# A change to a kernel

A Trainium2 kernel in Tile. Each change is traced through the code before it is run; then its result is given, and at the end why.

## The inputs

From the reference program:

~~~python
kernel_name = 'mk_perceiver_d2_seqx_r4_5b85a5'
~~~

The reference program's inputs, by name, type and shape:

~~~text
x: float32 [64, 64, 256]
ctx_1024: float32 [64, 256, 256]
mask_BxS2_ik0: int32 [64, 256]
L0_xattn_Wq: float32 [256, 256]
L0_xattn_bq: float32 [256]
L0_xattn_Wk: float32 [256, 256]
L0_xattn_bk: float32 [256]
L0_xattn_Wv: float32 [256, 256]
L0_xattn_bv: float32 [256]
L0_xattn_Wo: float32 [256, 256]
L0_xattn_bo: float32 [256]
L0_attn_context: float32 [2, 512, 192]
L0_attn_Wq: float32 [256, 1024]
L0_attn_Wk: float32 [192, 1024]
L0_attn_Wv: float32 [192, 1024]
L0_attn_Wout: float32 [1024, 256]
L0_attn_bout: float32 [256]
L0_ffn_ew: float32 [6, 3]
L0_ffn_act_w: float32 [6]
L0_ffn_We: float32 [20, 256, 256]
L0_ffn_be: float32 [20, 256]
L0_ffn_Wq: float32 [6, 256, 256]
L0_ffn_Wk: float32 [6, 256, 256]
L0_ffn_Wv: float32 [6, 256, 256]
L0_ffn_Wo: float32 [6, 256, 256]
L0_ffn_ln_g: float32 [256]
L0_ffn_ln_b: float32 [256]
L1_attn_A: float32 [16]
L1_attn_W_b: float32 [16, 256]
L1_attn_b_b: float32 [16]
L1_attn_W_c: float32 [256, 16]
L1_attn_b_c: float32 [256]
L1_attn_D: float32 [256]
L1_attn_W_t: float32 [1, 256]
L1_attn_b_t: float32 [1]
L1_attn_W_o: float32 [256, 256]
L1_attn_b_o: float32 [256]
L1_ffn_W_fc: float32 [1024, 256]
L1_ffn_b_fc: float32 [1024]
L1_ffn_A_fc: float32 [16, 256]
L1_ffn_B_fc: float32 [1024, 16]
L1_ffn_W_proj: float32 [256, 1024]
L1_ffn_b_proj: float32 [256]
L1_ffn_A_proj: float32 [16, 1024]
L1_ffn_B_proj: float32 [256, 16]
~~~

## The kernel

This version passes the check below. Parts that the changes do not touch are left out, as marked.

~~~python
import math
from contextlib import ExitStack
import concourse.bass as bass
import concourse.tile as tile
from concourse import mybir
from concourse.masks import make_identity
from concourse._compat import with_exitstack
class Event:
    def __init__(self):
        self.t = None
class Res:
    def __init__(self, n):
        self.free = [0.0] * n
class Thread:
    def __init__(self, gen, prio):
        self.gen, self.prio, self.ready, self.src, self.req, self.done = gen, prio, 0.0, None, None, Event()
class Sched:
    ENGINES = ("PE", "ACT", "DVE", "POOL", "Q")
    OF = {"PE": "PE", "ACT": "ACT", "DVE": "DVE", "POOL": "POOL", "Q": "Q", "A": "ACT"}
# ... lines 20 to 22 left out
        self.dma = self.dge = 0.0
# ... lines 24 to 34 left out
    def spawn(self, gen, prio=None):
        th = Thread(gen, self.n if prio is None else prio)
        self.n += 1
        if self.cur is not None:
            th.ready, th.src = self.cur.ready, self.cur.src
        self.threads.append(th)
        self._step(th)
        return th
    def curprio(self):
        return self.cur.prio
    def rel(self, r):
        r.free.append(self.cur.ready)
    def delay(self, ns):
        self.cur.ready += ns
    def set(self, ev):
        ev.t = self.cur.ready
    def _step(self, th, val=None):
        prev, self.cur = self.cur, th
        try:
            th.req = th.gen.send(val)
        except StopIteration:
            th.req = None
            th.done.t = th.ready
            self.threads.remove(th)
        self.cur = prev
    def _grant(self):
        moved = True
        while moved:
            moved = False
            for th in sorted(self.threads, key=lambda t: t.prio):
                r = th.req
                if isinstance(r, Thread):
                    r = r.done
# ... lines 68 to 71 left out
                elif isinstance(r, Event):
# ... lines 73 to 77 left out
                if t > th.ready:
                    th.ready, th.src = t, "DVE"
                self._step(th)
                moved = True
    def run(self):
        while True:
# ... lines 84 to 87 left out
            for th in self.threads:
                r = th.req
# ... lines 90 to 93 left out
                for o in r:
                    t = th.ready + self.lat(th.src, o[0])
# ... lines 96 to 100 left out
                    key = (t, th.prio, t + o[1])
                    if best is None or key < best[0]:
                        best = (key, th, o)
            if best is None:
                raise RuntimeError("deadlock: " + str([(t.prio, t.gen.__name__, t.req) for t in self.threads]))
            (s, _, _), th, o = best
            if isinstance(th.req, list):
                start = lambda o: max(th.ready + self.lat(th.src, o[0]), self.eng[self.OF[o[0]]])
                o = min(th.req, key=lambda o: start(o) + o[1])
# ... lines 110 to 113 left out
            if e in "QA":
# ... lines 115 to 118 left out
                th.ready, th.src = (self.dma + 930 if x else t + 640), None
            else:
                self.eng[e] = s + c
                th.ready, th.src = s + c, e
            self.busy[self.OF[e]] += c if e != "A" else 200
            self.log.append((s, c, e, th.gen.__name__, th.prio))
            self._step(th, e)
F32 = mybir.dt.float32
F32R = mybir.dt.float32r
BF16 = mybir.dt.bfloat16
F16 = mybir.dt.float16
I32 = mybir.dt.int32
AF = mybir.ActivationFunctionType
ALU = mybir.AluOpType
AX = mybir.AxisListType
PSUM = bass.MemoryType.PSUM
LN_EPS = 1e-5
PSCALE = 14.0 * math.log(2.0)
def PE(n, cols=512):
# ... lines 138 to 143 stand in the diff
    return "DVE", 1.042 * n + 66 + 61 * ap
def DVEF(n):
    return "DVE", 0.521 * n + 68
def POOL(n):
    return "POOL", 2.1 * n + 40
def Q(kb=64, wait=True):
    return "Q", 640.0, kb * 2.84, wait
def QT(kb):
    return "Q", 350.0 + kb * 3.5, kb * 3.5, True
class Ctx:
    def __init__(self, tc, es):
        self.tc, self.nc = tc, tc.nc
        self.s = Sched()
        nc = self.nc
        cp = es.enter_context(tc.tile_pool(name="const", bufs=1))
        self.ident = cp.tile([128, 128], F32, name="ident")
        make_identity(nc, self.ident)
# ... lines 161 to 164 left out
    def dma(self, out, in_, eng=None):
        if out.dtype == F32R:
            out = f(out)
        if in_.dtype == F32R:
            in_ = f(in_)
        (eng or self.nc.sync).dma_start(out, in_)
# ... lines 171 to 173 left out
class Buf:
    def __init__(self, k, es, name, bufs, shape, dtype=F32, space=None):
        kw = {"space": space} if space else {}
        self.pool = es.enter_context(k.tc.tile_pool(name=name, bufs=bufs, **kw))
        self.name, self.shape, self.dtype, self.res, self.k = name, shape, dtype, Res(bufs), k
    def get(self):
        yield self.res
        return self.pool.tile(self.shape, self.dtype, name=self.name)
    def on(self, op):
        yield op[0], op[1], self.res
        return self.pool.tile(self.shape, self.dtype, name=self.name)
    def rel(self):
        self.k.s.rel(self.res)
def f(ap):
    return ap.bitcast(F32)
def split_sb(k, hi, lo, src, n):
# ... lines 190 to 192 left out
    k.nc.vector.tensor_tensor(lo, src, f(hi), ALU.subtract)
def split_any(k, hi, lo, src, n):
    if (yield [DVEF(n), ACT(n)]) == "ACT":
        k.nc.scalar.copy(hi, src)
    else:
        k.nc.vector.tensor_copy(hi, src)
    w = yield [DVE(n), POOL(n)]
    (k.nc.vector if w == "DVE" else k.nc.gpsimd).tensor_tensor(lo, src, f(hi), ALU.subtract)
def split_ps(k, hi, lo, ps, n, bias=None, scale=None):
    nc = k.nc
    ap = bias is not None or scale is not None
    hf = f(hi) if hi.dtype == F32R else hi
    yield ACT(n, ap)
    if bias is not None:
        nc.scalar.activation(hi, ps, AF.Identity, bias=bias)
    elif scale is not None:
        nc.scalar.activation(hi, ps, AF.Copy, scale=scale)
    else:
        nc.scalar.copy(hi, ps)
    yield DVE(n, ap)
    if bias is not None:
        nc.vector.scalar_tensor_tensor(lo, ps, bias, hf, ALU.add, ALU.subtract)
    elif scale is not None:
        nc.vector.scalar_tensor_tensor(lo, ps, scale, hf, ALU.mult, ALU.subtract)
    else:
        nc.vector.tensor_tensor(lo, ps, hf, ALU.subtract)
def mm3(k, out, lhs, rhs, start=True, stop=True):
    n = len(lhs)
    for i, ((ah, al), (bh, bl)) in enumerate(zip(lhs, rhs)):
        k.nc.tensor.matmul(out, ah, bh, start=start and i == 0, stop=False)
        k.nc.tensor.matmul(out, ah, bl, start=False, stop=False)
        k.nc.tensor.matmul(out, al, bh, start=False, stop=stop and i == n - 1)
def layernorm(k, pool, xn, x, n):
# ... lines 226 to 233 left out
    yield "POOL", 800
    nc.gpsimd.tensor_scalar(rs, mv[:, :, 1], LN_EPS, None, ALU.add)
    nc.gpsimd.tensor_tensor(rs, rs, k.mhalf[:, :n], ALU.pow)
    for t in range(n):
        yield "DVE", 323
        nc.vector.tensor_scalar(xn[:, t], x[:, t], mv[:, t, 0:1], rs[:, t:t + 1], ALU.subtract, ALU.mult)
def transpose_split(k, b1, hi, lo, src, n):
    for c in range(2):
        ps = (yield from b1.on(PE(n, 128)))[:, :n * 128]
        for t in range(n):
            k.nc.tensor.transpose(ps[:, t * 128:(t + 1) * 128], src[:, t, c * 128:(c + 1) * 128], k.ident)
        yield from split_ps(k, hi[:, c], lo[:, c], ps, n * 128)
        b1.rel()
def load_wT(k, wp, tp, b1, name, w, n_out, n_in, perm=None):
# ... lines 248 to 260 left out
    for c in range(ni):
        for o0 in range(0, no, 4):
            m = min(4, no - o0)
            ps = yield from b1.on(PE(m, 128))
            for o in range(o0, o0 + m):
                nc.tensor.transpose(ps[:, (o - o0) * 128:(o - o0 + 1) * 128], nat[:, o, c * 128:(c + 1) * 128], k.ident)
            cs = slice(o0 * 128, (o0 + m) * 128)
            yield from split_ps(k, hi[:, c, cs], lo[:, c, cs], ps[:, :m * 128], m * 128)
# ... lines 269 to 285 left out
def load_hl(k, tp, hi, lo, dram, n, scale=None):
# ... lines 287 to 290 left out
    if scale is not None:
        yield DVEF(n)
        k.nc.vector.tensor_scalar(t, t, scale, None, ALU.mult)
    sh = lambda a: a if len(a.shape) == 2 else a.rearrange("p c d -> p (c d)")
    yield from split_sb(k, sh(hi), sh(lo), t, n)
class Ring:
    def __init__(self, tiles):
        self.tiles, self.res = list(tiles), Res(len(tiles))
    def get(self):
        yield self.res
        return self.tiles.pop(0)
    def rel(self, k, t):
        self.tiles.append(t)
        k.s.rel(self.res)
P1 = dict(NB=2,NK=2,xg=2,xn=2,xh=2,qh=1,cn=2,ch=3,kh=1,vr=2,e=5,mx=2,pT=6,o=3,oh=2,xo=3,b1=8,t=4)
def stage1(k, x_in, x_out, ctx, mask, wq, bq, wk, bk, wv, bv, wo, bo, nu=32):
    nc, tc, s = k.nc, k.tc, k.s
    es = ExitStack()
    with es:
        pool = lambda name, bufs, **kw: es.enter_context(tc.tile_pool(name=name, bufs=bufs, **kw))
        wp = pool("s1w", 1)
        b1 = Buf(k, es, "b1", P1["b1"], [128, 512], F32, PSUM)
# ... lines 313 to 373 left out
        with tc.tile_pool(name="s1t", bufs=P1["t"]) as tp:
# ... lines 375 to 399 left out
        vrp = Buf(k, es, "vr", P1["vr"], [128, 2, 8, 32])
        ep = Buf(k, es, "e", P1["e"], [128, 2, 2, 128])
        ptp = Buf(k, es, "pT", P1["pT"], [128, 2, 2, 2, 128], F16)
# ... lines 403 to 406 left out
        sp = pool("s1s", 6)
        psc = wp.tile([128, 1], F32, name="psc")
# ... lines 409 to 414 left out
        left = {}
        def qgroup(g):
# ... lines 417 to 428 left out
            for m in range(2):
                ps = (yield from b1.on(PE(7, 256)))[:, :256]
                ms = slice(m * 128, m * 128 + 128)
                nc.tensor.matmul(ps, W["bq"][:, ms], k.ones[:, :256], start=True, stop=False)
                mm3(k, ps, [(wh[:, c, ms], wl[:, c, ms]) for c in range(2)], [(xh[:, c], xl[:, c]) for c in range(2)], start=False)
                pv = ps.rearrange("p (u b s) -> p u b s", u=2, b=2)
# ... lines 435 to 457 left out
        def values(u, chl):
# ... lines 459 to 463 left out
            for t2 in range(2):
# ... lines 465 to 469 left out
                pv = ps.rearrange("p (t a d) -> p t a d", t=2, d=32)
# ... lines 471 to 483 left out
        def unit(u):
# ... lines 485 to 496 left out
            for m in range(2):
                ps = yield from b1.on(PE(6))
                ms = slice(m * 128, m * 128 + 128)
# ... lines 500 to 519 left out
        def maxima(u, b, j2, mx):
            qs, ks = qst[u % NB], kst[u % NK]
            sc = (yield from b1.on(PE(2, 256))).rearrange("p (j s) -> p j s", j=2)
# ... lines 523 to 527 left out
        def chain(u, b, j2, pt):
            qs, ks = qst[u % NB], kst[u % NK]
            sc = (yield from b1.on(PE(4, 128))).rearrange("p (j c s) -> p j c s", j=2, c=2)
# ... lines 531 to 547 left out
        def half(u, b, h, o):
            vv = vvs[u % NV]
            pts, ths = [], []
# ... lines 551 to 558 left out
            for j in range(4):
                if j == 0:
                    av = (yield from b1.on(op())).rearrange("p (j d) -> p j d", j=4)
# ... lines 562 to 578 left out
        def attend(u):
            yield qready[u]
            yield kready[u]
            mx = sp.tile([128, 16], F32, name="mx")
            ths = [s.spawn(maxima(u, b, j2, mx), prio=s.curprio()) for b in range(2) for j2 in range(4)]
# ... lines 584 to 599 left out
            os, ths = [], []
# ... lines 601 to 641 left out
def stage2(k, x_in, x_out, context, wq, wk, wv, wout, bout, ng=8):
    nc, tc, s = k.nc, k.tc, k.s
    es = ExitStack()
    with es:
        pool = lambda name, bufs, **kw: es.enter_context(tc.tile_pool(name=name, bufs=bufs, **kw))
        wp = pool("s2w", 1)
# ... lines 648 to 654 left out
        with ExitStack() as es2:
            b1 = Buf(k, es2, "b1", 8, [128, 512], F32, PSUM)
            t1 = es2.enter_context(tc.tile_pool(name="s2t1", bufs=1))
            wlp = Buf(k, es2, "wld", 2, [128, 1024])
            cn = t1.tile([128, 8, 192], F32, name="cn")
            cT = t1.tile([128, 2, 2, 1024], F32R, name="cT")
# ... lines 661 to 665 left out
            def ctx_():
# ... lines 667 to 675 left out
                for t2 in range(2):
                    for c, m in parts:
# ... lines 678 to 680 left out
                        cs = slice(512 * t2, 512 * t2 + 512)
                        yield from split_ps(k, cT[:m, 0, c, cs], cT[:m, 1, c, cs], ps[:m], 512)
                        b1.rel()
            def weight(i, nm, w):
                t = wld[nm] = t1.tile([128, 2, 1024], F32, name="w" + nm)
                hl = whl[nm] = wqs if nm == "q" else t1.tile([128, 2, 2, 1024], F32R, name="hl" + nm)
# ... lines 687 to 740 left out
            def project(hi, lo, lhs, rhs, ths, scale):
                for t in ths:
                    yield t
                ps = yield from b1.on(PE(6))
                mm3(k, ps, [cl(*lhs[:1], c, lhs[1]) for c in range(2)], [cl(*rhs[:1], c, rhs[1]) for c in range(2)])
                yield from split_ps(k, hi, lo, ps, 512, scale=scale)
                b1.rel()
            def prep():
# ... lines 749 to 754 left out
                for h in range(8):
                    for n in range(2):
                        ns = slice(512 * n, 512 * n + 512)
                        s.spawn(project(kT[:, h, 0, ns], kT[:, h, 1, ns], (whl["k"], slice(h * 128, h * 128 + 128)),
                                        (cT, ns), (tc_, tw["k"], ts), ksc))
                for t in range(8):
                    for n in range(2):
                        ns = slice(512 * n, 512 * n + 512)
                        s.spawn(project(vv[:, t, 0, ns], vv[:, t, 1, ns], (cT, slice(t * 128, t * 128 + 128)),
                                        (whl["v"], ns), (tc_, tw["v"], ts), vsc))
            evm = [Event() for _ in range(4)]
            s.spawn(prep())
            s.run()
        b1 = Buf(k, es, "b1", 1, [128, 512], F32, PSUM)
        scp = Buf(k, es, "sc", 2, [128, 1024], F32, PSUM)
        avp = Buf(k, es, "av", 1, [128, 512], F32, PSUM)
        acp = Buf(k, es, "acc", 1, [128, 4, 256], F32, PSUM)
        xnp = Buf(k, es, "xn", P2["xn"], [128, 4, 256])
        xhp = Buf(k, es, "xhl", P2["xh"], [128, 2, 2, 512], F32R)
        qp = Buf(k, es, "q", P2["q"], [128, 2, 512], F16)
        ep = Buf(k, es, "e", P2["e"], [128, 1024])
        pp = Buf(k, es, "p", P2["p"], [128, 2, 1024], F16)
        ptp = Buf(k, es, "pT", P2["pT"], [128, 2, 8, 256], F16)
        otp = Buf(k, es, "ot", P2["ot"], [128, 2, 512], F32R)
        xop = Buf(k, es, "xo", P2["xo"], [128, 4, 256])
        sp = pool("s2s", 6)
        xready = [Event() for _ in range(ng)]
        accs, xs, xos = {}, {}, {}
        def norm(g):
# ... lines 784 to 786 left out
            yield from layernorm(k, sp, xn, xn, 4)
# ... lines 788 to 790 left out
            s.set(xready[g])
        def tile_(g, h, qt, q, pT):
            sc = yield from scp.on(PE(6))
            qs = slice(128 * qt, 128 * qt + 128)
            for n in range(2):
                ns = slice(512 * n, 512 * n + 512)
                mm3(k, sc[:, ns], [(q[:, 0, qs], q[:, 1, qs])], [(kT[:, h, 0, ns], kT[:, h, 1, ns])])
            mx = sp.tile([128, 1], F32, name="mx")
            yield DVE(1024)
            nc.vector.tensor_reduce(mx, sc, AX.X, ALU.max, negate=True)
            yield "POOL", 262
            nc.gpsimd.tensor_scalar(mx, mx, esc, None, ALU.mult)
            e = yield from ep.get()
            rs = sp.tile([128, 1], F32, name="rs")
            yield "ACT", 1184
            nc.scalar.activation(e, sc, AF.Exp, bias=mx, scale=esc, accum_out=rs)
            scp.rel()
            yield "DVE", 271
            nc.vector.tensor_scalar(rs, rs, 2.0 ** -14, None, ALU.mult)
            nc.vector.reciprocal(rs, rs)
            p = yield from pp.get()
            yield ACT(1024, 1)
            nc.scalar.activation(p[:, 0], e, AF.Copy, scale=rs)
            yield DVE(1024, 1)
            nc.vector.scalar_tensor_tensor(p[:, 1], e, rs, p[:, 0], ALU.mult, ALU.subtract)
            ep.rel()
            yield QT(512)
            ps = slice(128 * (qt % 2), 128 * (qt % 2) + 128)
            nc.sync.dma_start_transpose(pT.rearrange("p l c q -> p (l c) q")[:, :, ps], p.rearrange("p l s -> p (l s)"))
            pp.rel()
        def head(g, h, prev):
# ... lines 822 to 825 left out
            hs = slice(128 * h, 128 * h + 128)
            mm3(k, ps, [(wqs[:, 0, c, hs], wqs[:, 1, c, hs]) for c in range(2)], [(xhl[:, 0, c], xhl[:, 1, c]) for c in range(2)])
            if h == 7:
                xhp.rel()
            yield from split_ps(k, q[:, 0], q[:, 1], ps, 512, scale=qsc)
            b1.rel()
            yield from attend(g, h, q, prev)
        def attend(g, h, q, prev):
            if h == 7:
                res = s.spawn(residual(g))
            pts, ths = [], []
            for q2 in range(2):
                pT = yield from ptp.get()
                pts.append(pT)
                ths.append([s.spawn(tile_(g, h, 2 * q2 + i, q, pT), prio=s.curprio() + 0.1 * q2) for i in range(2)])
            av = None
            for q2 in range(2):
                for t in ths[q2]:
# ... lines 844 to 846 left out
                if av is None:
                    av = yield from avp.get()
                pT = pts[q2]
                out = av[:, 256 * q2:256 * q2 + 256]
                n = 0
                for a, b in ((0, 0), (0, 1), (1, 0)):
                    for c in range(8):
                        if c % 4 == 0:
                            yield PE16(4, 256)
                        nc.tensor.matmul(out, vv[:, c, b, 128 * h:128 * h + 128], pT[:, a, c], start=n == 0, stop=n == 23)
                        n += 1
                ptp.rel()
            ot = yield from otp.get()
            yield from split_ps(k, ot[:, 0], ot[:, 1], av, 512, scale=vinv)
# ... lines 861 to 869 left out
            for t in range(4):
                ts = slice(128 * t, 128 * t + 128)
                yield PE(3, 256)
                mm3(k, acc[:, t], [(ot[:, 0, ts], ot[:, 1, ts])], [(wos[:, 0, h], wos[:, 1, h])], start=False, stop=h == 7 and t % 2 == 1)
            otp.rel()
            if h == 7:
# ... lines 876 to 878 left out
                nc.vector.tensor_tensor(xo, xo, acc, ALU.add)
# ... lines 880 to 886 left out
            k.dma(xo, x_in[g * 512:(g + 1) * 512].rearrange("(t p) d -> p t d", p=128))
        def main():
            prev = None
            for g in range(ng):
                s.spawn(norm(g), prio=100 * g)
                for h in range(8):
                    prev = s.spawn(head(g, h, prev), prio=100 * g + 10 * h + 1)
            return
            yield
        s.spawn(main())
        s.run()
NODES = 6
EDGES = []
_l = 0
for _c in range(NODES):
    _n = min(_c + 1, 5)
# ... lines 903 to 927 stand in the diff
            nc.sync.dma_start(gb[:, 0], ln_g.unsqueeze(0).to_broadcast([128, 256]))
            nc.sync.dma_start(gb[:, 1], ln_b.unsqueeze(0).to_broadcast([128, 256]))
            bcol = t1.tile([128, 20, 2], F32, name="bcol")
            for c in range(2):
                nc.sync.dma_start(bcol[:, :, c], be[:, 128 * c:128 * c + 128].rearrange("e p -> p e"))
            flat = lambda a: a.rearrange("p c d -> p (c d)")
            def nat(tp, w, n):
                t = tp.tile([128, 2, 256], F32, name="nat" + n)
                yield Q(256)
                k.dma(t, w.rearrange("(c p) d -> p c d", p=128))
                return t
            def col(w, v, out, scale=None, add=None):
                ps = yield from b1.on(("PE", 500))
                for m in range(2):
                    for c in range(2):
                        nc.tensor.matmul(ps[:, 2 * m:2 * m + 1], w[:, c, 128 * m:128 * m + 128], v[:, c:c + 1], start=c == 0, stop=c == 1)
                yield DVE(2)
                pv = ps[:, 0:4].rearrange("p (a b) -> p a b", b=2)[:, :, 0]
                if scale is None:
                    nc.vector.tensor_copy(out, pv)
                elif add is None:
                    nc.vector.tensor_scalar(out, pv, scale, None, ALU.mult)
                else:
                    nc.vector.scalar_tensor_tensor(out, pv, scale, add, ALU.mult, ALU.add)
                b1.rel()
            def prep(c, tp):
                eq, ek, ev = EDGES[c][:3]
                e0, e1, e2, ac = sc[:, 3 * c:3 * c + 1], sc[:, 3 * c + 1:3 * c + 2], sc[:, 3 * c + 2:3 * c + 3], sc[:, 18 + c:19 + c]
                def put(j, ps=None, sb=None, scale=None):
                    o = tp.tile([128, 2, 512], F32R, name="put")
                    if ps is not None:
                        yield from split_ps(k, o[:, 0], o[:, 1], ps, 512, scale=scale)
                        b1.rel()
                    else:
                        t = flat(sb)
                        yield DVEF(512)
                        nc.vector.tensor_scalar(t, t, scale, None, ALU.mult)
# ... lines 965 to 967 left out
                def fold(j, e, w, scale):
# ... lines 969 to 974 left out
                    for m in range(2):
                        for i in range(2):
                            nc.tensor.transpose(ps[:, 256 * m + 128 * i:256 * m + 128 * i + 128], we[:, i, 128 * m:128 * m + 128], k.ident)
                    yield from split_ps(k, flat(eh[:, 0]), flat(eh[:, 1]), ps, 512)
                    b1.rel()
                    for i in range(2):
# ... lines 981 to 984 left out
                        mm3(k, ps[:, 256 * i:256 * i + 256], [(eh[:, 0, m, 128 * i:128 * i + 128], eh[:, 1, m, 128 * i:128 * i + 128]) for m in range(2)],
                            [(xh[:, 0, m], xh[:, 1, m]) for m in range(2)])
                    yield from put(j, ps=ps, scale=scale)
                    return wx, we
                wx, we = yield from fold(1, eq, Wq[c], e0)
                yield from col(wx, bcol[:, eq], bias[:, c, 1], scale=e0)
                yield from put(0, sb=we, scale=e0)
                wx, _ = yield from fold(2, ek, Wk[c], e1)
                yield from col(wx, bcol[:, ek], bias[:, c, 2], scale=e1)
                wx, _ = yield from fold(3, ev, Wv[c], e2)
                bv = tp.tile([128, 2], F32, name="bv")
                yield from col(wx, bcol[:, ev], bv, scale=e2)
# ... lines 997 to 1000 left out
                if c < NODES - 1:
                    yield from col(wo, bv, bias[:, c, 0], scale=ac, add=bq)
                else:
                    ps = yield from b1.on(("PE", 2000))
                    for m in range(2):
                        nc.tensor.matmul(ps[:1, :256], bv[:, m:m + 1], wo[:, m], start=m == 0, stop=m == 1)
                    ber = tp.tile([1, 256], F32, name="ber")
                    yield Q(1)
                    k.dma(ber, be[eq:eq + 1])
                    yield DVE(512)
                    nc.vector.tensor_scalar(ber, ber, e0[:1], None, ALU.mult)
                    nc.vector.scalar_tensor_tensor(ber, ps[:1, :256], ac[:1], ber, ALU.mult, ALU.add)
                    b1.rel()
                    R["row"] = yield from row_hl(k, wp, tp, "brow", ber, 256)
                yield from put(4, sb=wo, scale=ac)
# ... lines 1016 to 1040 stand in the diff
        yp = Buf(k, es, "y", 1, [128, 256])
        sp = pool("s3s", 6)
        flight = Res(P3["S"])
        waves, n = [], 0
        while n < ng:
            m = P3["S"]
            m = min(m, ng - n)
            waves.append(list(range(n, n + m)))
            n += m
        wave_of = {g: w for w, gs in enumerate(waves) for g in gs}
        Wt, Wev, Wleft = {}, {}, {}
        for w, gs in enumerate(waves):
            for c in range(NODES):
                for j in range(5):
                    Wev[w, c, j] = Event()
                    Wleft[w, c, j] = len(gs)
        def weights():
            for w in range(len(waves)):
                for c in range(NODES):
                    for j in (2, 3, 1, 0, 4):
                        t = yield from wb.get()
                        s.delay(2000)
                        yield Q(512)
                        k.dma(t, wdr[c, :, j].rearrange("p l (c d) -> p l c d", c=2))
                        Wt[w, c, j] = t
                        s.set(Wev[w, c, j])
        def wget(g, c, j):
            w = wave_of[g]
            yield Wev[w, c, j]
            return Wt[w, c, j]
        def wdone(g, c, j):
            w = wave_of[g]
            Wleft[w, c, j] -= 1
            if Wleft[w, c, j] == 0:
                wb.rel()
        hl = lambda t, c, cs=slice(None): (t[:, 0, c, cs], t[:, 1, c, cs])
        def sub(g):
            P0 = 10000 * wave_of[g] + 10 * (g - waves[wave_of[g]][0])
            nodes, ready = {}, {c: Event() for c in range(-1, NODES)}
            uses = {c: 0 for c in range(-1, NODES)}
            for c in range(NODES):
                uses[EDGES[c][3]] += 3
                uses[EDGES[c][4]] += 1
# ... lines 1084 to 1119 stand in the diff
                yield started[c]
                yield ready[n]
# ... lines 1122 to 1242 stand in the diff
            yield flight
            t0 = g * 256
            x = yield from xp.get()
            yield Q(256)
            k.dma(x, x_in[t0:t0 + 256].rearrange("(t p) d -> p t d", p=128))
            yield from layernorm(k, sp, x, x, 2)
            nodes[-1] = yield from npool.get()
            yield from transpose_split(k, b1, nodes[-1][:, 0], nodes[-1][:, 1], x, 2)
            xp.rel()
            s.set(ready[-1])
# ... lines 1253 to 1272 stand in the diff
                if c < NODES - 1:
                    nodes[c] = yield from npool.get()
                    for m in range(2):
                        ps = (yield from b1.on(PE(12, 256)))[:, 0:256]
                        ms = slice(128 * m, 128 * m + 128)
                        mm3(k, ps, [hl(w0, q, ms) for q in range(2)] + [hl(w4, q, ms) for q in range(2)],
                            [hl(nodes[n], q) for q in range(2)] + [hl(cT, q) for q in range(2)])
                        yield from split_ps(k, nodes[c][:, 0, m], nodes[c][:, 1, m], ps, 256, bias=bias[:, c, 0, m:m + 1])
                        b1.rel()
                    used(n)
                    ctp.rel()
                    s.set(ready[c])
                else:
                    for p in range(2):
                        ts = slice(128 * p, 128 * p + 128)
                        if p == 0:
# ... lines 1289 to 1293 left out
                        mm3(k, out, [hl(nodes[n], q, ts) for q in range(2)] + [hl(cT, q, ts) for q in range(2)],
                            [hl(w0, q) for q in range(2)] + [hl(w4, q) for q in range(2)], start=False)
                    used(n)
                    ctp.rel()
                wdone(g, c, 0)
                wdone(g, c, 4)
            for p in range(2):
                out = ps[:, 256 * p:256 * p + 256]
                st = sp.tile([128, 6], F32, name="st")
                mv = sp.tile([128, 2], F32, name="mv")
                rs = sp.tile([128, 1], F32, name="rs")
# ... lines 1305 to 1307 left out
                yield "POOL", 900
                nc.gpsimd.tensor_scalar(rs, mv[:, 1:2], 1e-6, None, ALU.add)
# ... lines 1310 to 1315 left out
                nc.vector.tensor_scalar(y, out, mv[:, 0:1], rs, ALU.subtract, ALU.mult)
                yield POOL(256)
                nc.gpsimd.tensor_tensor(y, y, gb[:, 0], ALU.mult)
                yield POOL(256)
                nc.gpsimd.tensor_tensor(xo, xo, gb[:, 1], ALU.add)
                yield POOL(256)
                nc.gpsimd.tensor_tensor(xo, xo, y, ALU.add)
# ... lines 1323 to 1327 left out
        def main():
            s.spawn(weights(), prio=-1)
            for g in range(ng):
                s.spawn(sub(g), prio=10000 * wave_of[g] + 10 * (g - waves[wave_of[g]][0]))
# ... lines 1332 to 1335 left out
P4=dict(tail=2,NX=3,NZ=2,NH=2,xg=4,xn=3,cn=3,cT=2,cv=2,e=3,xT=2,sm=1,g=3)
MAGIC = 12582912.0
def stage4(k, x_in, x_out, ctx, A, W_b, b_b, W_c, b_c, D, W_t, b_t, W_o, b_o,
           W_fc, b_fc, A_fc, B_fc, W_proj, b_proj, A_proj, B_proj, ng=8):
    nc, tc, s = k.nc, k.tc, k.s
    es = ExitStack()
    with es:
        pool = lambda name, bufs, **kw: es.enter_context(tc.tile_pool(name=name, bufs=bufs, **kw))
        wp = pool("s4w", 1)
        b1 = Buf(k, es, "b1", 8, [128, 512], F32, PSUM)
# ... lines 1346 to 1354 left out
        col = lambda v: v.rearrange("(p o) -> p o", o=1)
        with ExitStack() as es2:
            tp = es2.enter_context(tc.tile_pool(name="s4t", bufs=2))
            t1 = es2.enter_context(tc.tile_pool(name="s4t1", bufs=1))
            def ssm():
# ... lines 1360 to 1367 left out
                for d, v in ((dc, D.rearrange("(c p) -> p c", p=128)), (bc, b_c.rearrange("(c p) -> p c", p=128)),
                             (wc, W_c.rearrange("(c p) n -> p c n", p=128)), (bo, b_o.rearrange("(o d) -> o d", o=1)),
                             (nat[0:16], W_b), (nat[32:48], W_t.to_broadcast([16, 256])), (small[:, 0:1], col(b_b)),
                             (small[:, 1:2], b_t.unsqueeze(0).to_broadcast([16, 1])), (small[:, 2:3], col(A))):
# ... lines 1372 to 1379 left out
                nc.vector.tensor_tensor(wo, f(woh), f(wol), ALU.add)
# ... lines 1381 to 1386 left out
                for c in range(2):
                    nc.tensor.transpose(ps[:, 48 * c:48 * c + 48], nat[:, 128 * c:128 * c + 128], k.ident[:48, :48])
                pv = ps[:, 0:96].rearrange("p (c n) -> p c n", c=2)
                yield from split_ps(k, wbt[:, 0], wbt[:, 1], pv, 96)
# ... lines 1391 to 1396 left out
                yield from split_ps(k, yst[0:16], yst[64:80], ps[:16, 0:256], 256)
                yield DVE(256)
                nc.vector.tensor_copy(yst[32:48], f(yst[0:16]))
                bs = tp.tile([1, 256], F32, name="bs")
                yield DVE(256)
                nc.vector.tensor_tensor(bs, ps[:1, 256:512], bo, ALU.add)
                b1.rel()
                r = yield from row_hl(k, tp, tp, "ybias", bs, 256)
                yield Q(1)
                k.dma(yst[96:98], r)
            def scale_of(m, o):
                c = t1.tile([128, 6], F32, name="sc" + o)
# ... lines 1409 to 1414 left out
                V.tensor_tensor(h[:, 1:2], c[:, 0:1], f(h[:, 0:1]), ALU.subtract)
                V.scalar_tensor_tensor(e, f(h[:, 0:1]), -127.0, m, ALU.mult, ALU.add)
                V.scalar_tensor_tensor(e, f(h[:, 1:2]), -127.0, e, ALU.mult, ALU.add)
                V.scalar_tensor_tensor(c[:, 0:1], e, 1.0 / 127.0, c[:, 0:1], ALU.mult, ALU.add)
                V.tensor_copy(h[:, 0:1], c[:, 0:1])
                V.tensor_tensor(h[:, 1:2], c[:, 0:1], f(h[:, 0:1]), ALU.subtract)
                V.reciprocal(c[:, 3:4], c[:, 0:1])
# ... lines 1422 to 1451 left out
            def weight(W, B_, A_, no, ni, out, o):
# ... lines 1453 to 1460 left out
                mx = t1.tile([128, 4], F32, name="mx" + o)
                cs, count = [], []
                def piece(i):
                    r0, nr, c0 = (2 * i, 2, 0) if ni == 256 else (i // 2, 1, 512 * (i % 2))
# ... lines 1465 to 1545 left out
        ep = Buf(k, es, "e", P4["e"], [128, 256])
# ... lines 1547 to 1550 left out
        sp = pool("s4s", 6)
        hl = lambda t, c, cs=slice(None): (t[:, 0, c, cs], t[:, 1, c, cs])
        def pair(g, p, xg):
# ... lines 1554 to 1569 left out
            cT = yield from chp.get()
# ... lines 1571 to 1577 left out
            sc = (yield from b1.on(PE(12, 256)))[:, 0:256]
            n = 0
            win = lambda t, l, c, b: t[:, l, c].rearrange("p b s -> p (b s)")[:, 64 * b:64 * b + 128]
            for b in range(2):
                bs = slice(256 * b, 256 * b + 256)
# ... lines 1583 to 1588 left out
            mx = sp.tile([128, 1], F32, name="mx")
# ... lines 1590 to 1605 left out
            av = (yield from b1.on(PE(12, 256)))[:, 0:256]
# ... lines 1607 to 1634 left out
        def group(g):
            xg = yield from xp.get()
            ths = [s.spawn(pair(g, p, xg), prio=s.curprio() + p) for p in range(4)]
# ... lines 1638 to 1677 left out
            def hidden(m):
                ps = yield from b1.on(PE(6))
                ms = slice(128 * m, 128 * m + 128)
# ... lines 1681 to 1688 left out
                (nc.gpsimd if w == "POOL" else nc.vector).tensor_tensor(hid[:, 1, m], gl, f(hid[:, 0, m]), ALU.subtract)
                gp.rel()
            ths = [s.spawn(hidden(m)) for m in range(8)]
# ... lines 1692 to 1746 left out
~~~

## The check

Each version is built for the chip and then run in the instruction-level simulator with its race detector on. The run must end, and the outputs must be finite and agree with the reference within bounds. A version can fail by a data race, a semaphore race, a deadlock, NaN or inf, wrong values, a read of memory that it has not written, or a refusal by the build. The simulator fills memory that was never written with NaN and refuses most reads of bytes that still belong to an earlier tile. Tile gives a tile its slot at its first write; tiles of one tag take their slots in the order in which the code first writes them, while other ready work may be reordered; a deadlock over slots is found when the kernel is built.

## Change 1, to the kernel above

~~~diff
--- before.py
+++ after.py
@@ -138,6 +138,8 @@
     return "PE", n * max(108.7, cols / 2.4)
 def PE16(n, cols):
     return "PE", n * max(17.0, cols / 2.4 + 2.5)
+def PES(n, cols):
+    return "PE", 400.0 + n * cols * 4 / 2.4 / 4
 def ACT(n, ap=0):
     return "ACT", 0.833 * n + 55 + 93 * ap
 def DVE(n, ap=0):
@@ -903,25 +905,23 @@
     EDGES.append((_l + _n - 1, _l, _l + _n // 2, _c - 1, _c - _n, _c - _n + _n // 2))
     _l += _n
 RS32 = 32 ** -0.5
-P3 = dict(S=4, qz=3, ke=2, vn=3, wt=6, e=2, p=2, pT=2, kc=2, b1=8, node=16)
+P3 = dict(S=4, qc=4, kc=5, vn=5, wt=6, e=3, pT=4, b1=4, node=16)
 def stage3(k, x_in, x_out, ew, act_w, We, be, Wq, Wk, Wv, Wo, ln_g, ln_b, ng=16):
     nc, tc, s = k.nc, k.tc, k.s
     es = ExitStack()
     with es:
         pool = lambda name, bufs, **kw: es.enter_context(tc.tile_pool(name=name, bufs=bufs, **kw))
         wp = pool("s3w", 1)
-        b1 = Buf(k, es, "b1", P3["b1"], [128, 512], F32, PSUM)
         wdr = pool("s3d", 1, space=bass.MemoryType.DRAM).tile([NODES, 128, 5, 2, 512], F32R, name="wdr")
         bias = wp.tile([128, NODES, 3, 2], F32, name="bias")
         gb = wp.tile([128, 2, 256], F32, name="gb")
-        psc = wp.tile([128, 1], F32, name="psc")
-        nc.vector.memset(psc, PSCALE)
         eps6 = wp.tile([128, 1], F32, name="eps6")
         nc.vector.memset(eps6, 1e-6)
         R = {}
         with ExitStack() as es2:
             tps = [es2.enter_context(tc.tile_pool(name=f"s3t{c}", bufs=1)) for c in range(NODES)]
             t1 = es2.enter_context(tc.tile_pool(name="s3t1", bufs=1))
+            b1 = Buf(k, es2, "b1", 8, [128, 512], F32, PSUM)
             sc = t1.tile([128, 24], F32, name="sc")
             nc.sync.dma_start(sc[:, 0:18], ew.rearrange("a b -> (a b)").unsqueeze(0).to_broadcast([128, 18]))
             nc.sync.dma_start(sc[:, 18:24], act_w.unsqueeze(0).to_broadcast([128, 6]))
@@ -1016,25 +1016,18 @@
             for c in range(NODES):
                 s.spawn(prep(c, tps[c]))
             s.run()
-        qzr = Ring([wp.tile([128, 2, 4, 128], F32R, name=f"qz{i}") for i in range(P3["qz"])])
-        ker = Ring([wp.tile([128, 4, 4, 256], F32R, name=f"ke{i}") for i in range(P3["ke"])])
-        vnr = Ring([wp.tile([128, 2, 3, 8, 33], BF16, name=f"vn{i}") for i in range(P3["vn"])])
-        ppr = Ring([wp.tile([128, 2, 8, 2, 64], F16, name=f"p{i}") for i in range(P3["p"])])
-        for t in qzr.tiles + ker.tiles:
-            nc.gpsimd.memset(f(t), 0.0)
-        for t in ppr.tiles:
-            nc.gpsimd.memset(t, 0.0)
+        vnr = Ring([wp.tile([128, 2, 8, 33], F32, name=f"vn{i}") for i in range(P3["vn"])])
         for t in vnr.tiles:
-            nc.gpsimd.memset(t, 0.0)
-            nc.gpsimd.memset(t[:, :, 0, :, 32:33], 1.0)
+            nc.gpsimd.memset(t[:, :, :, 32:33], 1.0)
         wb = Buf(k, es, "wt", P3["wt"], [128, 2, 2, 256], F32R)
         npool = Buf(k, es, "node", P3["node"], [128, 2, 2, 256], F32R)
-        kcp = Buf(k, es, "kc", P3["kc"], [128, 4, 256], F32R)
-        vrp = Buf(k, es, "vr", 2, [128, 8, 32])
-        ep = Buf(k, es, "e", P3["e"], [128, 8, 64])
-        ptp = Buf(k, es, "pT", P3["pT"], [128, 2, 8, 128], F16)
-        op = Buf(k, es, "o", 2, [128, 8, 32])
-        o3p = Buf(k, es, "o33", 2, [128, 8, 33])
+        b1 = Buf(k, es, "b1", P3["b1"], [128, 512], F32, PSUM)
+        scp = Buf(k, es, "sc", 1, [128, 4, 512], F32, PSUM)
+        kcp = Buf(k, es, "kc", P3["kc"], [128, 2, 256])
+        qcp = Buf(k, es, "qc", P3["qc"], [128, 2, 256])
+        ep = Buf(k, es, "e", P3["e"], [128, 4, 4, 64])
+        ptp = Buf(k, es, "pT", P3["pT"], [128, 4, 128])
+        op = Buf(k, es, "o", 2, [128, 4, 4, 32])
         ctp = Buf(k, es, "cT", 2, [128, 2, 2, 256], F32R)
         xp = Buf(k, es, "x", 1, [128, 2, 256])
         xop = Buf(k, es, "xo", 1, [128, 256])
@@ -1084,36 +1077,36 @@
                 uses[EDGES[c][5]] += 1
             kev = {c: Event() for c in range(NODES)}
             vev = {c: Event() for c in range(NODES)}
-            vcnt = {c: [] for c in range(NODES)}
-            qev = {(c, m): Event() for c in range(NODES) for m in range(2)}
-            cev = {c: Event() for c in range(NODES)}
+            qev = {c: Event() for c in range(NODES)}
             started = {c: Event() for c in range(NODES + 1)}
             ke, qz, vs = {}, {}, {}
             def used(n):
                 uses[n] -= 1
                 if uses[n] == 0:
                     npool.rel()
+            def project(c, n, j, out, m, i, done):
+                ms = slice(128 * m, 128 * m + 128)
+                ps = (yield from b1.on(PE(6, 256)))[:, 0:256]
+                w = Wt[wave_of[g], c, j]
+                mm3(k, ps, [hl(w, q, ms) for q in range(2)], [hl(nodes[n], q) for q in range(2)])
+                done()
+                col = bias[:, c, i, m:m + 1]
+                if (yield [ACT(256, 1), DVE(256, 1)]) == "ACT":
+                    nc.scalar.activation(out[:, m], ps, AF.Identity, bias=col)
+                else:
+                    nc.vector.tensor_scalar(out[:, m], ps, col, None, ALU.add)
+                b1.rel()
             def keys(c):
                 n = EDGES[c][4]
                 yield started[c]
                 yield ready[n]
-                w = yield from wget(g, c, 2)
-                kc = yield from kcp.get()
-                for m in range(2):
-                    ps = (yield from b1.on(PE(6, 256)))[:, 0:256]
-                    ms = slice(128 * m, 128 * m + 128)
-                    mm3(k, ps, [hl(w, q, ms) for q in range(2)], [hl(nodes[n], q) for q in range(2)])
-                    yield from split_ps(k, kc[:, 2 * m], kc[:, 2 * m + 1], ps, 256, bias=bias[:, c, 2, m:m + 1])
-                    b1.rel()
+                yield from wget(g, c, 2)
+                t = ke[c] = yield from kcp.get()
+                nop = lambda: None
+                yield from project(c, n, 2, t, 0, 2, nop)
+                yield from project(c, n, 2, t, 1, 2, nop)
                 used(n)
                 wdone(g, c, 2)
-                t = ke[c] = yield from ker.get()
-                s.delay(500)
-                for h in range(4):
-                    yield Q(128, h == 3)
-                    r = slice(32 * h, 32 * h + 32)
-                    k.dma(t[r, :, h], kc[r])
-                kcp.rel()
                 s.set(kev[c])
             def values(c):
                 n = EDGES[c][5]
@@ -1122,121 +1115,102 @@
                 w = yield from wget(g, c, 3)
                 vn = vs[c] = yield from vnr.get()
                 for p in range(2):
-                    r = yield from vrp.get()
                     ts = slice(128 * p, 128 * p + 128)
                     ps = (yield from b1.on(PE(6, 256)))[:, 0:256]
                     mm3(k, ps, [hl(nodes[n], q, ts) for q in range(2)], [hl(w, q) for q in range(2)])
-                    s.spawn(split3(c, vn, p, ps, r, vcnt[c]), prio=s.curprio())
+                    pv = ps.rearrange("p (h d) -> p h d", d=32)
+                    if (yield [ACT(256), DVE(256)]) == "ACT":
+                        nc.scalar.copy(vn[:, p, :, 0:32], pv)
+                    else:
+                        nc.vector.tensor_copy(vn[:, p, :, 0:32], pv)
+                    b1.rel()
                 used(n)
                 wdone(g, c, 3)
-            def split3(c, vn, p, ps, r, cnt):
-                pv = ps.rearrange("p (h d) -> p h d", d=32)
-                v = [vn[:, p, j, :, 0:32] for j in range(3)]
-                yield ACT(256)
-                nc.scalar.copy(v[0], pv)
-                yield DVE(256)
-                nc.vector.tensor_tensor(r, pv, v[0], ALU.subtract)
-                b1.rel()
-                yield "ACT", 313.0
-                nc.scalar.copy(v[1], r)
-                yield "POOL", 640
-                nc.gpsimd.tensor_tensor(v[2], r, v[1], ALU.subtract)
-                vrp.rel()
-                cnt.append(p)
-                if len(cnt) == 2:
-                    s.set(vev[c])
-            def queries(c, m):
+                s.set(vev[c])
+            def queries(c):
                 n = EDGES[c][3]
                 yield ready[n]
-                w = yield from wget(g, c, 1)
-                t = qz[c, m] = yield from qzr.get()
-                ps = (yield from b1.on(PE(6, 256)))[:, 0:256]
-                ms = slice(128 * m, 128 * m + 128)
-                mm3(k, ps, [hl(w, q, ms) for q in range(2)], [hl(nodes[n], q) for q in range(2)])
-                used(n)
-                if m == 1:
-                    wdone(g, c, 1)
-                pv = ps.rearrange("p (b s) -> p b s", b=4)
-                yield from split_ps(k, t[:, 0, :, 0:64], t[:, 1, :, 0:64], pv, 256, bias=bias[:, c, 1, m:m + 1])
+                yield from wget(g, c, 1)
+                t = qz[c] = yield from qcp.get()
+                ths = [s.spawn(project(c, n, 1, t, m, 1, lambda: used(n)), prio=s.curprio()) for m in range(2)]
+                for th in ths:
+                    yield th
+                wdone(g, c, 1)
+                s.set(qev[c])
+            def attention(c, box):
+                yield kev[c]
+                yield qev[c]
+                q_, k_ = qz[c], ke[c]
+                sc = yield from scp.on(PES(32, 64))
+                for b in range(4):
+                    bs = slice(64 * b, 64 * b + 64)
+                    for m in range(2):
+                        for i in range(4):
+                            r = slice(32 * i, 32 * i + 32)
+                            nc.tensor.matmul(sc[64 * m:64 * m + 64, i, bs], q_[r, m, bs], k_[r, m, bs], start=True, stop=True)
+                qcp.rel()
+                kcp.rel()
+                sv = sc[:, :, 0:256].rearrange("p i (b s) -> p i b s", b=4)
+                mx = sp.tile([128, 4, 4], F32, name="mx")
+                yield DVE(1024)
+                nc.vector.tensor_reduce(mx, sv, AX.X, ALU.max)
+                e = yield from ep.get()
+                yield DVE(1024)
+                nc.vector.tensor_tensor(e, sv, mx.unsqueeze(3).to_broadcast([128, 4, 4, 64]), ALU.subtract)
+                scp.rel()
+                yield ACT(1024)
+                nc.scalar.activation(e, e, AF.Exp, scale=RS32)
+                ths, pts = [], []
+                def transposed(p, pT):
+                    ps = yield from b1.on(PE(4, 128))
+                    for i in range(4):
+                        nc.tensor.transpose(ps[:, 128 * i:128 * i + 128], e[:, i, 2 * p:2 * p + 2].rearrange("p b s -> p (b s)"), k.ident)
+                    if (yield [ACT(512), DVE(512)]) == "ACT":
+                        nc.scalar.copy(pT.rearrange("p i s -> p (i s)"), ps)
+                    else:
+                        nc.vector.tensor_copy(pT.rearrange("p i s -> p (i s)"), ps)
+                    b1.rel()
+                for p in range(2):
+                    pT = yield from ptp.get()
+                    pts.append(pT)
+                    ths.append(s.spawn(transposed(p, pT), prio=s.curprio()))
+                for t in ths:
+                    yield t
+                ep.rel()
+                yield vev[c]
+                vn = vs[c]
+                avs = []
+                for b in range(2):
+                    avs.append((yield from b1.get()))
+                yield PES(32, 33)
+                for p in range(2):
+                    for i in range(4):
+                        for b in range(2):
+                            for m in range(2):
+                                r, ms = slice(64 * b, 64 * b + 64), slice(64 * m, 64 * m + 64)
+                                c0 = 33 * (4 * p + i)
+                                nc.tensor.matmul(avs[b][ms, c0:c0 + 33], pts[p][r, i, ms], vn[r, p, 4 * m + i], start=True, stop=True)
+                ptp.rel()
+                ptp.rel()
+                vnr.rel(k, vn)
+                o = yield from op.get()
+                for b in range(2):
+                    av = avs[b][:, 0:264].rearrange("p (x d) -> p x d", d=33)
+                    r = sp.tile([128, 8], F32, name="r")
+                    yield "DVE", 460
+                    nc.vector.reciprocal(r, av[:, :, 32])
+                    nc.vector.tensor_tensor(o.rearrange("p (a b) i d -> p b a i d", b=2)[:, b], av[:, :, 0:32].rearrange("p (a i) d -> p a i d", a=2),
+                                            r.rearrange("p (a i) -> p a i", a=2).unsqueeze(3).to_broadcast([128, 2, 4, 32]), ALU.mult)
+                    b1.rel()
+                cT = yield from ctp.get()
+                ps = yield from b1.on(PE(4, 128))
+                for b in range(4):
+                    nc.tensor.transpose(ps[:, 128 * b:128 * b + 128], o[:, b].rearrange("p i d -> p (i d)"), k.ident)
+                op.rel()
+                view = lambda t: t.rearrange("p m (b s) -> p b m s", b=4)
+                yield from split_ps(k, view(cT[:, 0]), view(cT[:, 1]), ps.rearrange("p (b m s) -> p b m s", b=4, m=2), 512)
                 b1.rel()
-                s.set(qev[c, m])
-            def pair(c, p, cT, left):
-                yield kev[c]
-                for m in range(2):
-                    yield qev[c, m]
-                    q_, k_ = qz[c, m], ke[c]
-                    if m == 0:
-                        sc = (yield from b1.on(PE(6, 256))).rearrange("p (m h s) -> p m h s", m=2, h=4)
-                    else:
-                        yield PE(6, 256)
-                    n = 0
-                    for b in range(2):
-                        q0 = (2 * p + b) * 128 - 64 * b
-                        qv = [q_[:, l].rearrange("p b s -> p (b s)")[:, q0:q0 + 128] for l in range(2)]
-                        kv = [k_[:, 2 * m + l, :, (2 * p + b) * 64:(2 * p + b) * 64 + 64] for l in range(2)]
-                        for a, d in ((0, 0), (0, 1), (1, 0)):
-                            nc.tensor.matmul(sc[:, m], qv[a], kv[d], start=n == 0, stop=n == 5)
-                            n += 1
-                    left[m] -= 1
-                    if left[m] == 0:
-                        qzr.rel(k, q_)
-                        if m == 1:
-                            ker.rel(k, k_)
-                sc = sc.rearrange("p m h s -> p (m h) s")
-                mx = sp.tile([128, 8], F32, name="mx")
-                yield DVE(512)
-                nc.vector.tensor_reduce(mx, sc, AX.X, ALU.max)
-                e = yield from ep.get()
-                yield DVE(512)
-                nc.vector.tensor_tensor(e, sc, mx.unsqueeze(2).to_broadcast([128, 8, 64]), ALU.subtract)
-                b1.rel()
-                yield "ACT", 613.0
-                nc.scalar.activation(e, e, AF.Exp, bias=psc, scale=RS32)
-                P = yield from ppr.get()
-                hb = [(slice(64 * b, 64 * b + 64), b) for b in range(2)]
-                for r, b in hb:
-                    yield ACT(512)
-                    nc.scalar.copy(P[r, 0, :, b], e[r])
-                for r, b in hb:
-                    yield POOL(512)
-                    nc.gpsimd.tensor_tensor(P[r, 1, :, b], e[r], P[r, 0, :, b], ALU.subtract)
-                ep.rel()
-                pT = yield from ptp.get()
-                yield QT(512)
-                nc.sync.dma_start_transpose(pT.rearrange("p l h q -> p (l h) q"), P.rearrange("p l h b s -> p (l h b s)"))
-                ppr.rel(k, P)
-                yield vev[c]
-                o3 = yield from o3p.get()
-                for h2 in range(2):
-                    av = (yield from b1.on(PE16(4, 165))).rearrange("p (h d) -> p h d", h=4)
-                    for h in range(4):
-                        nc.tensor.matmul(av[:, h, 0:99], pT[:, 0, 4 * h2 + h], vs[c][:, p, :, 4 * h2 + h], start=h == 0, stop=False)
-                        nc.tensor.matmul(av[:, h, 0:66], pT[:, 1, 4 * h2 + h], vs[c][:, p, 0:2, 4 * h2 + h], start=False, stop=h == 3)
-                    yield DVE(396)
-                    nc.vector.tensor_reduce(o3[:, 4 * h2:4 * h2 + 4], av[:, :, 0:99].rearrange("p h (k d) -> p h d k", k=3), AX.X, ALU.add)
-                    b1.rel()
-                ptp.rel()
-                left[2] -= 1
-                if left[2] == 0:
-                    vnr.rel(k, vs[c])
-                r = sp.tile([128, 8], F32, name="r")
-                o = yield from op.get()
-                yield "DVE", 550
-                nc.vector.reciprocal(r, o3[:, :, 32])
-                nc.vector.tensor_tensor(o, o3[:, :, 0:32], r.unsqueeze(2).to_broadcast([128, 8, 32]), ALU.mult)
-                o3p.rel()
-                if not cT:
-                    cT.append(None)
-                    cT[0] = yield from ctp.get()
-                    s.set(cev[c])
-                yield cev[c]
-                cs = slice(128 * p, 128 * p + 128)
-                ps = (yield from b1.on(PE(2, 128)))[:, 0:256].rearrange("p (m s) -> p m s", m=2)
-                for m in range(2):
-                    nc.tensor.transpose(ps[:, m], o[:, 4 * m:4 * m + 4].rearrange("p h d -> p (h d)"), k.ident)
-                op.rel()
-                yield from split_ps(k, cT[0][:, 0, :, cs], cT[0][:, 1, :, cs], ps, 256)
-                b1.rel()
+                box.append(cT)
             for c in range(NODES):
                 s.spawn(keys(c), prio=P0 + 100 * c + 2)
                 s.spawn(values(c), prio=P0 + 100 * c + 3)
@@ -1253,20 +1227,17 @@
             s.set(started[0])
             for c in range(NODES):
                 base = P0 + 100 * c
-                for m in range(2):
-                    s.spawn(queries(c, m), prio=base + m)
-                left = [2, 2, 2]
-                ct = []
-                ths = [s.spawn(pair(c, p, ct, left), prio=base + 5 + p) for p in range(2)]
-                yield qev[c, 1]
+                s.spawn(queries(c), prio=base)
+                box = []
+                th = s.spawn(attention(c, box), prio=base + 5)
+                yield qev[c]
                 yield kev[c]
                 yield vev[c]
                 s.set(started[c + 1])
                 if c == NODES - 1:
                     s.rel(flight)
-                for t in ths:
-                    yield t
-                cT = ct[0]
+                yield th
+                cT = box[0]
                 n = EDGES[c][3]
                 w0 = yield from wget(g, c, 0)
                 w4 = yield from wget(g, c, 4)
~~~

### Trace

1. The hunks in order.
- `PES`: a cost figure for the scheduler, no memory.
- `P3`: `b1=4`, new `qc=4`, `kc=5`, `vn=5`, `e=3`, `pT=4`; `qz`, `ke`, `p` dropped.
- Stage 3 head: `b1` moves into `es2` with 8 banks; `psc` is removed.
- Pools: rings `qzr`, `ker`, `ppr` go; `vnr` becomes F32 [128,2,8,33]; new `b1` (4), `scp` (1 × [128,4,512]), `kcp`, `qcp`, `ep`, `ptp`, `op` in F32.
- `sub`: `project`, rewritten `keys`, `values`, `queries`; `attention` replaces `pair`; DMA spreading and DMA transposes go.
- Main loop: one `attention` thread per node, result through `box`.

2. PSUM space. During `prep`, `b1` holds 8 banks; `es2` closes after `s.run()`. Then `b1` takes 4 banks, and one `scp` tile is 4·512·4 = 8192 bytes, 4 banks: 8 in all. `col`, `put` and `fold` read `b1` by closure and finish before the rebinding.

3. SBUF space. New working buffers: vn 10560, kc 10240, qc 8192, e 12288, pT 8192, o 4096, about 53.6 KB. The old ones (qz 12288, ke 32768, vn 9504, p 8192, kc 8192, vr 2048, e 4096, pT 8192, o 2048, o33 2112) came to about 89 KB. It shrinks.

4. Is every byte of `vn` written before its read? The memset sets `t[:, :, :, 32:33]` once; `values` writes `vn[:, p, :, 0:32]` for p=0,1 and only then does `s.set(vev[c])`. The attention waits `yield vev[c]` and reads 33 columns. The ones column is never overwritten on reuse, and `vnr.rel(k, vn)` comes after the last matmul. `ke` and `qz` get both m halves before `kev` and `qev` are set: `keys` runs the two projections inline, `queries` joins both threads.

5. Node counting. `uses[EDGES[c][3]] += 3`: two calls by `lambda: used(n)`, one in the output step. Keys call `used` once, values once. The weight releases are one per group for each j. All match the counters.

6. Score matmuls, b=0,m=0,i=0: stationary `q_[0:32,0,0:64]`, moving `k_[0:32,0,0:64]`, output `sc[0:64,0,0:64]`. Middle, b=2,m=1,i=1: rows 32:64, columns 128:192, output partitions 64:128, bank 1. Last, b=3,m=1,i=3: rows 96:128, output `sc[64:128,3,192:256]`. Head is 4m+i in each case. Both operands are F32 with equal start partitions.
Do different row tiles write one bank? The Trainium skill's PSUM page says two row tiles of TensorE in one bank collide, and queue order does not protect them. Row tile i is tied to bank i here, since each `i` spans 512 fp32 = 2 KiB. The two m values in one bank are column tiles of the same row tile.

7. Does `start=True` on each of eight matmuls per bank lose data? It clears bits, not bytes, and nothing accumulates, so every product stays. Columns 256:512 of each bank are not read: `sc[:, :, 0:256]`.

8. Is row start 96 legal? The Trainium skill's TensorE page gives tile positions at 0/32/64/96 and output columns following the start partition; 32 rows by 64 columns starting at 0 or 64 fits whole strips. A stricter builder check cannot be seen.

9. Softmax. `mx` is [128,4,4]; the subtraction takes one PSUM input and one broadcast SBUF input, then `scp.rel()`. Exp has scale RS32 and no shift; the row maximum gives 1, so the sum is at least 1. The 14-bit shift of `psc` served fp16 only, and no printed line still reads it.

10. Transposes. `e[:, i, 2*p:2*p+2]` is [(m,q),(b,s)], 128 by 128; the result is pT[64b+key, i, 64m+q]. All four fill one bank [128,512], copied flat into `pT`. `ep.rel()` follows the join of both threads.

11. Value matmuls, p=0,i=0,b=0,m=0: rows 0:64, `avs[0][0:64,0:33]`. Middle, p=1,i=1,b=0,m=1: c0=165, `avs[0][64:128,165:198]`, head 5. Last, p=1,i=3,b=1,m=1: rows 64:128, c0=231, `avs[1][64:128,231:264]`, head 7. Row tile b writes only bank `avs[b]`, so the collision is avoided again. 264 columns fit 512. Value token 128p+64b+key matches the key block 2p+b.

12. Normalisation. `o` is viewed with block = 2a+b, and `[:, b]` gives [128,2,4,32]; av's x index is 4a+i. Shapes agree, the denominator is column 32, and the reads cover the written 0:264. Transposing `o[:, b]` puts 32i+d on partitions and (m,s) on columns; `view` writes cT at m, 64b+s. Every byte of cT[:,0] and cT[:,1] is covered: 4·2·64 = 512 columns.

13. Can taking two `b1` slots one after another deadlock? `b1.get()` is called twice with 4 slots. A thread there still holds two `pT`; `ptp` has 4, so at most two threads wait, each holding one slot. Can `pT` itself lock? Four threads would need one each, all still holding `e`, and `ep` has 3.

14. Past `ptp.rel()` the count loosens. Two threads could each hold two `avs` and wait on `op` (2), whose two holders wait for a `b1` slot for the output transpose. That cycle is possible in the counts. Reaching it needs four attentions bunched past their scores, but `scp` has one slot, and each attention spends two `DVE(1024)` passes, about 1133 ns each, before `scp.rel()`. The normalising steps cost 460 ns each. The bunching is unlikely; the printed lines do not exclude it outright.

15. Other slots. Within a wave a group holds at most `ke` for c and c+1; the one for c frees once its scores run, which need events already set and the one `scp` slot. In Tile's order, each `rel()` is written after the tile's last access and before the next `get`, so a first write always finds a slot whose users stand earlier in the program. `avs` is first written later than its get, which only lowers the live count. `mx` and `r` are used within consecutive vector steps, with 6 buffers.

16. Removed waits. The removed DMA spreads and transposes took their own buffers with them; the rest of the data flow is tracked by Tile through tiles.

17. Weighing. No certain fault appears. The riskiest new access is the row-tiled score write, closed by `sc[64 * m:64 * m + 64, i, bs]`, which gives each row tile its own bank. Residual risks are the slot cycle of step 14 and an unseen builder rule on row start 96. The forecast is a pass.

Verdict before the run: it passes the check (chance of passing: 75 in 100).

### Result

The version passed the check. It also gave the right result on a Trainium2 chip.

## Why change 1 passed

A near version deadlocked:

~~~text
DeadlockException: Deadlock detected!
Tile wt_28289 (needed by I-28318, InstDMACopy from kernel.py::172) is waiting for a slot of tag 'wt' (without tag= or offset=, a tile's tag is its name) of pool 'wt' (bufs=6); all of that tag's slots are held by wt_27342, wt_27547, wt_27636, wt_27713, wt_28009, wt_28072.
[cut]
~~~

From that version to this one:

~~~diff
--- before.py
+++ after.py
@@ -1136,5 +1136,4 @@
                 for th in ths:
                     yield th
-                used(n)
                 wdone(g, c, 1)
                 s.set(qev[c])
~~~

The count of node readers is where this rewrite could most easily have broken. `uses[EDGES[c][3]] += 3` allows three releases per query node. `lambda: used(n)` runs once for each of the two m halves, and the `used(n)` after the output `mm3` is the third. This rule comes from the code: `used` calls `npool.rel()` when the count reaches zero, so the calls must equal the count and the last must follow the last read.

The near version has a further `used(n)` in `queries`. Nodes 3 and 4 are read only as query nodes and count exactly 3. There the third call comes before `attention` has finished, while `hl(nodes[n], ...)` in the output step is still to be written. The scheduler may then grant that slot, and code for a new node can precede the old node's last read.

Tile found that build at a deadlock: `wt_28289` waits for a slot of `wt`, and all six are held. The message names no node tile and is cut. Likely a node write waits for a slot whose last reader stands later, and the stalled matmuls keep the weights held. The only line that differs is that call. The row-tile rule was the other risk; `sc[64 * m:64 * m + 64, i, bs]` gives each row tile its own bank.

The trace in hindsight. Step 5 decided it: two calls by the lambda and one in the output step equal the three counted, which is exactly what the near version breaks. The forecast named the score write as riskiest, and step 6 closed that as well. Steps 8 and 14 left doubts open. The build accepted row start 96, and the chip run gave the right result. The cycle of step 14 did not arise in the order that was built; other orders are not run. Step 8 left a stricter builder check as unseen.

To carry over. When a change moves buffer releases into callbacks or spawned threads, recount every release call against the counter's initial value for each tile, and check that the last call follows the last read in the emitted code.
